# Recommender click scores: GRU, target attention, attention-gated GRU and MLP

A Trainium2 kernel in Tile, and a series of changes to it. Each change is traced through the code, then its result is given.

`gru_phase` runs 100 steps over two halves of 512 batch columns: TensorE fills PSUM gates, ScalarE applies sigmoid and tanh, VectorE and GpSimd combine states, and the transposed states go to `keys_d` while a running-maximum softmax pools them. `augru_phase` walks the same steps with the batch reordered. Indirect DMAs from the gpsimd queue bring rows into the four `rows` slots of `kp3`, `load_key` transposes them, and `half_step` alternates between the halves. `predict` turns each finished group of 128 items into scores; those of groups 1 to 7 are scattered to `early_d` and collected by `earlier_results`. Waits derived from each tile's reads and writes order the engines, and a limited number of slots per tag orders the reuse of memory.

## The inputs

The reference program's inputs, by name, type and shape:

~~~text
r_user_embedding: float32 [1024, 128]
r_item_historical_embedding: float32 [1024, 100, 128]
r_item_embedding: float32 [1024, 128]
r_mask: int32 [1024, 100]
r_sequential_length: int32 [1024]
L0_rec_gru_Wih: float32 [384, 128]
L0_rec_gru_Whh: float32 [384, 128]
L0_rec_gru_bih: float32 [384]
L0_rec_gru_bhh: float32 [384]
L0_rec_att_W0: float32 [80, 512]
L0_rec_att_b0: float32 [80]
L0_rec_att_W1: float32 [40, 80]
L0_rec_att_b1: float32 [40]
L0_rec_att_W2: float32 [1, 40]
L0_rec_att_b2: float32 [1]
L0_rec_aug_Wr: float32 [128, 256]
L0_rec_aug_br: float32 [128]
L0_rec_aug_Wu: float32 [128, 256]
L0_rec_aug_bu: float32 [128]
L0_rec_aug_Wh: float32 [128, 256]
L0_rec_aug_bh: float32 [128]
L0_rec_ph_W0: float32 [200, 640]
L0_rec_ph_b0: float32 [200]
L0_rec_ph_W1: float32 [80, 200]
L0_rec_ph_b1: float32 [80]
L0_rec_ph_W2: float32 [1, 80]
L0_rec_ph_b2: float32 [1]
~~~

## The kernel

This version passes the check below. Parts that the changes do not touch are left out, as marked.

~~~python
from contextlib import ExitStack
import concourse.bass as bass
import concourse.tile as tile
from concourse import mybir
from concourse.bass import ts
from concourse.masks import make_identity
from concourse._compat import with_exitstack
F32 = mybir.dt.float32
BF16 = mybir.dt.bfloat16
I32 = mybir.dt.int32
U8 = mybir.dt.uint8
AF = mybir.ActivationFunctionType
ALU = mybir.AluOpType
AX = mybir.AxisListType
PSUM = bass.MemoryType.PSUM
DRAM = bass.MemoryType.DRAM
P = 128
B = 1024
T = 100
HB = 512
NH = B // HB
NG = B // P
GH = HB // P
R = 32
KH = HB // R
NK = B // R
A0, A1 = 80, 40
M0, M1 = 200, 80
MC = 100
QA, QB = (2, 3), (3, 2)
# ... lines 31 to 34 left out
SC = tuple(R * b + A1 - R for b in QB)
# ... lines 36 to 39 left out
ENDS = (*range(8, 81, 8), 86, 90, 93, 96, 98, T)
G = 4
WHOLE = 1
READ = [G] * WHOLE + [2 * G] * ((T - WHOLE * G) // (2 * G))
READ += [T - sum(READ)] * (sum(READ) < T)
FIRST = [sum(READ[:q]) for q in range(len(READ))]
AHEAD = 2
GATHER = 70
EIGHTH, LEAST = 8, 96
LINES = (((0, 2, 38), (16, 8, 41)), ((0, 40, 41),))
ROOM = [
# ... lines 51 to 53 left out
ALIVE = [[min(HB, 2 * -(-r // (2 * EIGHTH))) for r in room] for room in ROOM] + [[HB] * T]
WIDTHS = [[max(LEAST, n) for n in alive] for alive in ALIVE]
FREE_BANK, EARLY_BANKS, LATE_BANKS = 6, (2, 5, 6, 0), (3, 4, 1)
PR = P // NH
BQ = B // (P // R)
HALF_TIME = T // 2
@with_exitstack
def kernel_body(ctx: ExitStack, tc: tile.TileContext, a: dict, out: bass.AP):
    nc = tc.nc
    const = ctx.enter_context(tc.tile_pool(name="const", bufs=1))
    dram = ctx.enter_context(tc.tile_pool(name="dram", bufs=1, space=DRAM))
    keys_d = [
        dram.tile([B, n * P] if q < WHOLE else [NK * P, n * R], F32, name=f"keys_d{q}")
        for q, n in enumerate(READ)
    ]
    mask_d = dram.tile([T, B], BF16, name="mask_d")
    inv_d = dram.tile([B, 2], I32, name="inv_d")
    over_d = dram.tile([1, 1], I32, name="over_d")
    att_d = [dram.tile([T, HB], F32, name=f"att_d{i}") for i in range(NH)]
    pooled_d = dram.tile([B, P], F32, name="pooled_d")
    rlen_d = dram.tile([NG, P], F32, name="rlen_d")
    part_d = dram.tile([B, M0], F32, name="part_d")
    early_d = dram.tile([B, 1], F32, name="early_d")
    def load(name, shape, src=None, dt=F32):
        t = const.tile(shape, dt, name=name)
        nc.sync.dma_start(out=t, in_=a[name] if src is None else src)
        return t
    ident = const.tile([P, P], F32, name="ident")
    item = const.tile([P, B], F32, name="item")
    hist = const.tile([P, B], F32, name="hist")
    pooled = const.tile([P, NK, R], F32, name="pooled")
    idx = const.tile([P, GH, NH * 2], I32, name="idx")
    idx_k = const.tile([P, KH, NH], I32, name="idx_k")
    idx_p = const.tile([P, HB // PR], I32, name="idx_p")
    h3 = [const.tile([P, HB], F32, name=f"h3_{i}") for i in range(NH)]
    mid = ctx.enter_context(tc.tile_pool(name="mid", bufs=2))
    kx = ctx.enter_context(tc.tile_pool(name="kx", bufs=NH))
    later = {}
    def gather(dst, src, g, i):
        nc.gpsimd.indirect_dma_start(
            out=dst,
            out_offset=None,
            in_=src,
            in_offset=bass.IndirectOffsetOnAxis(ap=idx[:, g, 2 * i : 2 * i + 1], axis=0),
        )
    rows = {}
    def load_rows(q, i, width, tiles):
        n = READ[q]
        if q < WHOLE:
            r = rows[q, i] = tiles.tile([P, GH, n * P], F32, tag="once", name="rows")
            for g in range(GH):
                gather(r[:, g, :], keys_d[q], g, i)
                yield
            return
        parts, tag = (2, "kt") if tiles is kx else (1, "rows")
        some = [
            tiles.tile([P, KH // parts, n * R], F32, tag=tag, name="rows") for _ in range(parts)
        ]
        rows[q, i] = some
        for k in range(-(-width // R)):
            part, at = divmod(k, KH // parts)
            r = some[part]
            if later.get("pace") is not None:
                nc.gpsimd.tensor_copy(r[:, at, 0:1], later["pace"])
            nc.gpsimd.indirect_dma_start(
                out=r[:, at, :],
                out_offset=None,
                in_=keys_d[q],
                in_offset=bass.IndirectOffsetOnAxis(ap=idx_k[:, k, i : i + 1], axis=0),
            )
            yield
    def all_of(steps):
        for _ in steps:
            pass
    def gru_phase(pools):
        wih = const.tile([P, 3, P], F32, name="wih")
        nc.sync.dma_start(out=wih, in_=a["wih"])
        xp = pools.enter_context(tc.tile_pool(name="xp", bufs=8))
        x_first = xp.tile([P, HB], F32, name="x")
        nc.scalar.dma_start(out=x_first, in_=a["hist_x"][0][:, :HB])
        bih = load("bih", [P, 3])
        bhh = load("bhh", [P, 3])
        x_second = xp.tile([P, HB], F32, name="x")
        nc.scalar.dma_start(out=x_second, in_=a["hist_x"][0][:, HB:])
        whh = load("whh", [P, 3, P])
        nc.sync.dma_start(out=item, in_=a["item"])
        pre = pools.enter_context(tc.tile_pool(name="pre", bufs=1))
        brz = const.tile([P, 2], F32, name="brz")
        nc.gpsimd.memset(hist, 0.0)
        table = pre.tile([P, 1], F32, name="table")
        nc.scalar.activation(table, hist[:, 0:1], AF.Sigmoid)
        wk, wkq, wq, w12, bm = [], [], [], [], []
        for i in range(NH):
            for l, n in ((wk, "wk"), (wkq, "wkq"), (wq, "wq"), (w12, "w12_")):
                l.append(const.tile([P, P], F32, name=f"{n}{i}"))
                nc.gpsimd.memset(l[i], 0.0)
            bm.append(const.tile([P, 1], F32, name=f"bm{i}"))
            nc.gpsimd.memset(bm[i], 0.0)
        s_bs = []
        for j in range(2 * NH):
            s_bs.append(const.tile([P, HB], F32, name=f"s_b{j}"))
            nc.gpsimd.memset(s_bs[j], 0.0)
        q0 = pre.tile([P, B], F32, name="q0")
        hp = pools.enter_context(tc.tile_pool(name="hp", bufs=5))
        wp = pools.enter_context(tc.tile_pool(name="wp", bufs=2))
        sp = pools.enter_context(tc.tile_pool(name="sp", bufs=2))
        kp = pools.enter_context(tc.tile_pool(name="kp", bufs=3 * NH))
        ps = pools.enter_context(tc.tile_pool(name="ps", bufs=6, space=PSUM))
        pa = pools.enter_context(tc.tile_pool(name="pa", bufs=2, space=PSUM))
        idle = wp.tile([P, HB], F32, tag="kq", name="idle", bufs=2 * NH)
        nc.vector.memset(idle, 0.0)
        for _ in range(2):
            p = pa.tile([P, HB], F32, tag="a", name="pd")
# ... lines 167 to 186 left out
        def item_part():
            for i in range(NH):
                pq = ps.tile([P, HB], F32, tag="g", name="pq")
                nc.tensor.matmul(
                    pq, lhsT=wq[i], rhs=item[:, ts(i, HB)], start=True, stop=True
                )
                nc.scalar.activation(q0[:, ts(i, HB)], pq, AF.Identity, bias=bm[i])
        def load_later():
            once = dict(tag="once")
            mask_ti = mid.tile([T, B], I32, name="mask_ti", **once)
            nc.sync.dma_start(out=mask_ti, in_=a["mask_ti"])
            nc.sync.dma_start(
                out=early_d.rearrange("(p c) o -> p (c o)", p=P), in_=hist[:, : B // P]
            )
            yield
            mask_tb = mid.tile([T, B], BF16, name="mask_tb", **once)
            nc.scalar.copy(mask_tb, mask_ti)
            nc.sync.dma_start(out=mask_d, in_=mask_tb)
            yield
            on = pre.tile([P, NK, T], U8, name="on")
            later["on"] = on
            for i in reversed(range(NH)):
                mask_i = mid.tile([P, KH, T], I32, name="mask_i", **once)
                for p in range(0, P, R):
                    nc.sync.dma_start(
                        out=mask_i[p : p + R],
                        in_=a["mask"][ts(i, HB), :].rearrange("(k r) t -> r k t", r=R),
                    )
                yield
                nc.vector.tensor_scalar(
                    on[:, ts(i, KH), :], mask_i, 1.0, None, ALU.is_equal
                )
            len_i = pre.tile([P, NG], I32, name="len_i")
            nc.sync.dma_start(out=len_i, in_=a["len_i"].rearrange("(g p) -> p g", p=P))
            step_i = pre.tile([P, T], I32, name="step_i")
            nc.gpsimd.iota(step_i, pattern=[[1, T]], base=0, channel_multiplier=0)
            ids = pre.tile([P, NG, 2], I32, name="ids")
            nc.gpsimd.iota(ids[:, :, 0], pattern=[[P, NG]], base=0, channel_multiplier=1)
            rooms = []
            for j, lines in enumerate(LINES):
                rooms.append(pre.tile([1, T], I32, name=f"room_i{j}"))
# ... lines 228 to 236 left out
            length = pre.tile([P, NG], F32, name="length")
            nc.scalar.copy(length, len_i)
            step = pre.tile([P, T], F32, name="step")
            nc.scalar.copy(step, step_i)
            own = pre.tile([P, NG], F32, name="own")
            nc.scalar.copy(own, ids[:, :, 0])
            room = []
            for j, room_i in enumerate(rooms):
                room.append(pre.tile([1, T], F32, name=f"room{j}"))
                nc.scalar.copy(room[-1], room_i)
            yield
            alive = mid.tile([P, NG, T], F32, name="alive", **once)
# ... lines 249 to 254 left out
            ones = pre.tile([P, 1], F32, name="ones")
            nc.gpsimd.memset(ones, 1.0)
            rlen = pre.tile([P, NG], F32, name="rlen")
            nc.vector.reciprocal(rlen, length)
            nc.sync.dma_start(out=rlen_d.rearrange("g p -> p g"), in_=rlen)
            len_r = mid.tile([P, B], I32, name="len_r", **once)
            nc.sync.dma_start(out=len_r, in_=a["len_i"].partition_broadcast(P))
            yield
            count = ps.tile([1, T], F32, tag="g", name="count")
# ... lines 264 to 267 left out
            over = pre.tile([1, len(LINES)], F32, name="over")
# ... lines 269 to 279 left out
            over_i = pre.tile([1, 1], I32, name="over_i")
# ... lines 281 to 283 left out
            order = mid.tile([P, B], F32, name="order", **once)
            nc.scalar.copy(order, len_r)
            yield
            row = mid.tile([P, B], F32, name="row", **once)
# ... lines 288 to 299 left out
            r3 = pre.tile([P, 1], F32, name="r3")
            quarter = pre.tile([P, 1], F32, name="quarter")
# ... lines 302 to 310 left out
            place = pre.tile([P, NG], F32, name="place")
# ... lines 312 to 319 left out
            rank = pre.tile([P, NG], F32, name="rank")
            rank_i = pre.tile([P, NG], I32, name="rank_i")
            for g in range(NG):
                above = mid.tile([P, B], F32, name="above", **once)
# ... lines 324 to 351 left out
            place_i = pre.tile([P, KH, NH, 2], I32, name="place_i")
            len_k = pre.tile([P, NK], I32, name="len_k")
# ... lines 354 to 364 left out
            last = pre.tile([P, NK], F32, name="last")
            nc.scalar.copy(last, len_k)
            column = pre.tile([P, R], F32, name="column")
            nc.vector.tensor_scalar(column, step[:, :R], quarter, None, ALU.add)
            yield
            used = pre.tile([P, NK, R], U8, name="used")
# ... lines 371 to 395 left out
        class Half:
            def __init__(self, i):
                self.i = i
                self.cols = ts(i, HB)
                self.ks = ts(i, KH)
                self.h = {}
                self.mv = self.copy = None
                self.first = {}
                self.todo = []
                self.x = {0: x_second if i else x_first}
                self.m = {}
                self.kt = {}
                self.s_bs = s_bs[i::NH]
            def load(self, t, again=False):
                if t or again:
                    x = xp.tile([P, HB], F32, name="x")
                    nc.sync.dma_start(out=x, in_=a["hist_x"][t][:, self.cols])
                    self.x[t] = x
            def load_mask(self, t):
                m = xp.tile([P, HB], BF16, name="m")
                nc.sync.dma_start(
                    out=m, in_=mask_d[t, self.cols].partition_broadcast(P)
                )
                self.m[t] = m
            def history(self, t):
                acc = hist[:, self.cols]
                x, m = self.x[t], self.m.pop(t)
                d = wp.tile([P, HB], F32, tag="kw", name="xm")
                nc.gpsimd.tensor_mul(d, x, m)
                nc.gpsimd.tensor_add(acc, acc, d)
            def gru(self, t, after_gate, after_sum):
                x = self.x[t]
                h = self.h[t - 1] if t else hist[:, self.cols]
                hn = hp.tile([P, HB], F32, tag="h", name="hn")
                self.h[t] = hn
                def gate(g, parts):
                    p = ps.tile([P, HB], F32, tag="g", name=f"ps{g}")
                    for j, (w, v) in enumerate(parts):
                        for q in range(P // R):
                            nc.tensor.matmul(
                                p[ts(q, R), :],
                                lhsT=w[:, g, ts(q, R)],
                                rhs=v,
                                start=(j == 0),
                                stop=(j == len(parts) - 1),
                            )
                    return p
                both = ((wih, x), (whh, h)) if t else ((wih, x),)
                pr = gate(0, both)
                r = wp.tile([P, HB], F32, tag="r", name="r")
# ... lines 446 to 451 left out
                u = wp.tile([P, HB], F32, tag="u", name="u")
                if t:
                    nc.vector.scalar_tensor_tensor(
                        out=u,
                        in0=ph,
                        scalar=bhh[:, 2:3],
                        in1=r,
                        op0=ALU.add,
                        op1=ALU.mult,
                    )
                else:
                    nc.vector.tensor_scalar_mul(u, r, bhh[:, 2:3])
                nc.vector.tensor_add(pi, pi, u)
                nc.scalar.activation(pi, pi, AF.Tanh, bias=bih[:, 2:3])
                nc.scalar.activation(pz, pz, AF.Sigmoid, bias=brz[:, 1:2])
                after_sum()
                d = wp.tile([P, HB], F32, tag="d", name="d")
                nc.vector.tensor_sub(d, h, pi)
                nc.vector.tensor_mul(d, pz, d)
                nc.vector.tensor_add(pi, pi, d)
                kq = wp.tile([P, HB], F32, tag="kq", name="kq", bufs=2 * NH)
                nc.vector.tensor_mul(kq, pi, item[:, self.cols])
                self.first[t] = hn, kq
                self.copy = hn, pi
            def keep(self):
                if self.copy is not None:
                    nc.scalar.copy(*self.copy)
                    self.copy = None
            def transpose(self, t):
                q, n = divmod(t, G)
                h = self.h.pop(t) if t < T - 1 else self.h[t]
                if n == 0:
                    self.kt[q] = (kx if q % 4 == 1 else kp).tile(
                        [P, KH, G, R], F32, tag="kt", name="kt"
                    )
                kt = self.kt[q]
                nc.vector.transpose(kt[:, :, n, :], h.rearrange("p (k r) -> p k r", r=R))
                if q < WHOLE:
                    to = keys_d[q][self.cols, :].rearrange(
                        "(k r) (n a c) -> n a r k c", r=R, n=G, c=R
                    )
                    for p in range(P // R):
                        nc.sync.dma_start(
                            out=to[n, p], in_=kt[p * R : (p + 1) * R, :, n, :]
                        )
                elif n == G - 1 and t < T - 1:
                    self.store(q)
            def store(self, q):
                row, part = divmod(q - WHOLE, 2)
                nc.sync.dma_start(
                    out=keys_d[WHOLE + row].rearrange("(k p) m -> p k m", p=P)[
                        :, self.ks, ts(part, G * R)
                    ],
                    in_=self.kt[q].rearrange("p k n c -> p k (n c)"),
                )
            def pool(self, count, eng):
                while count and self.todo:
                    e, n, t = self.todo.pop(0)
                    count -= t is not None
                    acc = pooled[:, self.ks, :]
                    psum = eng is nc.vector and e[1] is not None
                    w = e[psum][:, self.ks, n].unsqueeze(2).to_broadcast(acc.shape)
                    if t is None:
                        eng.tensor_mul(acc, acc, w)
                        continue
                    k = self.kt[t // G][:, :, t % G, :]
                    if t == 0:
                        eng.tensor_mul(acc, k, w)
                    else:
                        if psum:
                            d = blocked(banks["kw"])
                        else:
                            d = wp.tile([P, KH, R], F32, tag="kw", name="kw")
                        eng.tensor_mul(d, k, w)
                        eng.tensor_add(acc, acc, d)
                    if t is not None and t % G == G - 1:
                        del self.kt[t // G]
            def load_features(self):
                self.rlen = xp.tile([P, HB], F32, tag="x", name="rlen")
                nc.sync.dma_start(
                    out=self.rlen,
                    in_=rlen_d.rearrange("g p -> (g p)")[self.cols].partition_broadcast(P),
                )
                self.user = xp.tile([P, HB], F32, tag="x", name="user")
                nc.sync.dma_start(out=self.user, in_=a["user"][:, self.cols])
            def cross_features(self):
                acc = hist[:, self.cols]
                nc.gpsimd.tensor_mul(acc, acc, self.rlen)
                self.cross = xp.tile([P, HB], F32, tag="x", name="cross")
                nc.gpsimd.tensor_mul(self.cross, item[:, self.cols], acc)
            def features(self, g):
                if g == 0:
                    self.part = kp.tile([P, GH, M0], F32, tag="kt", name="part")
# ... lines 545 to 565 left out
        def blocked(t):
            return t.rearrange("p (k r) -> p k r", r=R)
# ... lines 568 to 570 left out
        def attend(t):
            p = left[t] = [pa.tile([P, HB], F32, tag="a", name="pm") for _ in halves]
            old = [half.mv if t else hist[:, half.cols] for half in halves]
            k_rows = slice(0 if t <= T else 2 * R, P)
            def pack(i, q, w, v, start, stop):
                s = ts(q, R)
                nc.tensor.matmul(p[i][s, :], lhsT=w[:, s], rhs=v, start=start, stop=stop)
            def first(i, q, j):
                if t < T:
                    w = (wk, wkq)[j][i]
                    pack(i, q, w, halves[i].first[t][j], j == 0 and q != QB[i], j == 1)
            def more(i, q):
                pack(i, q, w12[i][k_rows, :], old[i][k_rows, :], True, q == QA[i] or t >= T)
            for turn in range(2 * NH):
                i, j = divmod(turn, 2)
                for q in range(2):
                    first(i, q, j)
                if i == 0:
                    for q in range(2, P // R):
                        more((QA, QB)[j].index(q), q)
                else:
                    for q in range(2, P // R):
                        first(QB.index(q), q, j)
        blocks = [0, *ENDS]
        soft = {"stages": [], "exp": None, "j": 0}
        def take(t):
            if t < 0:
                return
            p = left.pop(t)
            rows = slice(0 if t < T else 2 * R, P)
            sums = []
            for half in halves:
                if t < T:
                    sums.append(wp.tile([P, HB], F32, name="f"))
                    nc.vector.tensor_add(sums[-1], p[half.i], q0[:, half.cols])
            for half in halves:
                half.mv = wp.tile([P, HB], F32, name="mv", bufs=4)
                to, of, bias = half.mv[rows, :], p[half.i][rows, :], bm[half.i][rows, :]
                if t < T:
                    nc.scalar.activation(to, sums[half.i], AF.Relu)
                else:
                    nc.scalar.activation(to, of, AF.Relu, bias=bias)
            s, j = t - 2, soft["j"]
            if s < 0:
                return
            for half in halves:
                nc.sync.dma_start(
                    out=s_bs[NH * (j % 2) + half.i].rearrange("(p r) f -> p r f", r=R)[
                        :, s - blocks[j], :
                    ],
                    in_=half.mv[SC[half.i] : SC[half.i] + 1, :]
                    .unsqueeze(1)
                    .to_broadcast([1, P // R, HB]),
                )
            if s == blocks[j + 1] - 1:
                softmax()
        def softmax():
# ... lines 628 to 633 left out
            e = sp.tile([P, NK, 2 * G + 1], F32, name="e", bufs=3)
# ... lines 635 to 640 left out
            top = sp.tile([P, NK], F32, name="top", bufs=3)
            den = sp.tile([P, NK], F32, name="den", bufs=3)
# ... lines 643 to 645 left out
            def scores(i):
                ks = ts(i, KH)
                if banks:
                    pt = blocked(banks["pt"])
                else:
                    pt = pa.tile([P, KH, R], F32, tag="a", name="pt")
                nc.vector.transpose(
                    pt, s_bs[NH * (j % 2) + i].rearrange("p (k r) -> p k r", r=R)
                )
                nc.vector.tensor_mul(e[:, ks, :n], pt[:, :, :n], on[:, ks, :])
            def tops():
                scores(1)
                nc.vector.tensor_reduce(top_n, e[:, :, :n], AX.X, ALU.max)
                if j:
                    nc.vector.tensor_max(top, top_n, top_old)
                    nc.vector.tensor_sub(e[:, :, n], top_old, top_n)
                    if both[1] is not None:
                        nc.vector.tensor_scalar_min(e[:, :, n], e[:, :, n], 0.0)
                nc.vector.tensor_sub(
                    e[:, :, :n], e[:, :, :n], top.unsqueeze(2).to_broadcast([P, NK, n])
                )
                soft["exp"] = exponents
            def exponents():
                nc.scalar.activation(e[:, :, :rows], e[:, :, :rows], AF.Exp)
            def sums():
                nc.vector.tensor_mul(e[:, :, :n], e[:, :, :n], on)
                nc.vector.tensor_reduce(den_n, e[:, :, :n], AX.X, ALU.add)
                if j:
                    old = sp.tile([P, NK], F32, name="old")
# ... lines 675 to 690 left out
        def stage(count=1):
            for _ in range(count):
                if soft["stages"]:
                    soft["stages"].pop(0)()
        def exponents():
            if soft["exp"] is not None:
                soft["exp"]()
                soft["exp"] = None
        def nothing():
            pass
# ... lines 701 to 703 left out
        def gather_early(n):
            for _ in range(n):
                next(more_early)
# ... lines 707 to 712 left out
            def loads():
                for half in halves:
                    for m in range(1, AHEAD + 1) if s == 0 else (AHEAD,):
                        if s + m < T:
                            half.load(s + m)
                            if s + m >= late:
                                half.load_mask(s + m)
                    if s == T - AHEAD:
                        half.load_features()
                if more_history and due == 0:
                    halves[i].load(n, again=True)
                    halves[i].load_mask(n)
            def after_gate():
                halves[1].keep()
                if s:
                    take(s - 2)
                loads()
# ... lines 730 to 764 left out
        b = [ps.tile([P, HB], F32, tag="g", name="last") for _ in range(6)]
        banks.update(e=[b[0], b[1]], kw=b[3], pt=b[2], f=[b[4], b[5]])
        features = [half.features(g) for half in halves for g in range(GH)]
        def some(*these):
            for f in these:
                next(features[f])
        gather_early(4)
        halves[1].keep()
        take(T - 2)
        attend(T - 1)
        stage(2)
        weights = soft["e"][0]
        exponents()
        some(0, 1)
        take(T - 1)
        some(0, 1)
        attend(T)
        some(2)
        for half in halves:
            half.transpose(T - 1)
        stage()
        n = ENDS[-3] - ENDS[-4] + 1
        copy = banks["e"][0][:, : NK * n].rearrange("p (k n) -> p k n", n=n)
        nc.vector.tensor_copy(copy, weights[:, :, :n])
        for half in halves:
            half.todo = [
                ((w[0], copy if w[0] is weights else None), n, t) for w, n, t in half.todo
            ]
        halves[0].pool(T, nc.gpsimd)
        halves[1].pool(1, nc.vector)
        stage()
        take(T)
        some(2)
        attend(T + 1)
        some(3, 4)
        stage()
        take(T + 1)
        exponents()
        some(3, 4)
        some(5, 6)
        for half in halves:
            half.store((T - 1) // G)
        halves[1].pool(T, nc.vector)
        stage()
        gather_early(3)
        halves[0].pool(T, nc.gpsimd)
        some(5, 6)
        some(7)
        stage(2)
        exponents()
        some(7)
        stage()
        halves[0].pool(T, nc.gpsimd)
        halves[1].pool(T, nc.vector)
        all_of(more_early)
        for half in reversed(halves):
            t = blocked(s_bs[NH * (soft["j"] % 2) + half.i])
            nc.vector.tensor_mul(t, later["used"][:, half.ks, :], pooled[:, half.ks, :])
# ... lines 823 to 826 left out
    def augru_phase(pools, widths, alive):
        qp = pools.enter_context(tc.tile_pool(name="qp3", bufs=4 * NH))
        fp = pools.enter_context(tc.tile_pool(name="fp3", bufs=NH))
        kp = pools.enter_context(tc.tile_pool(name="kp3", bufs=4))
        wp = pools.enter_context(tc.tile_pool(name="wp3", bufs=3))
        sp = pools.enter_context(tc.tile_pool(name="sp3", bufs=2))
        ps = [
            pools.enter_context(tc.tile_pool(name=f"ps3_{n}", bufs=1, space=PSUM))
            for n in range(7)
        ]
        pa = pools.enter_context(tc.tile_pool(name="pa3", bufs=1, space=PSUM))
        wr, wu, wh = later["wr"], later["wu"], later["wh"]
        keys, att, opened, resets, states = {}, {}, {}, {}, {}
        later["pace"] = None
        ring = [*LATE_BANKS, *EARLY_BANKS]
        def bank(name, n=None):
            if n is None:
                n = ring.pop(0)
                ring.append(n)
            return ps[n].tile([P, HB], F32, tag="g", name=name)
        def first_step(i):
            k = keys.pop((0, i))
            gates = []
            for j, (n, f) in enumerate((("u", AF.Sigmoid), ("h", AF.Tanh))):
                if j:
                    p = pa.tile([P, HB], F32, tag="a", name=f"p{n}")
                else:
                    p = bank(f"p{n}", FREE_BANK)
                nc.tensor.matmul(p, lhsT=later["w" + n][:, 1, :], rhs=k, start=True, stop=True)
                gate = fp.tile([P, HB], F32, name=f"first_{n}")
                nc.scalar.activation(gate, p, f, bias=later["b" + n])
                gates.append(gate)
            return gates
        def gather_weights(i):
            r = wp.tile([P, GH, P], F32, tag="att_r", name="att_r", bufs=2)
            for g in range(GH):
                gather(r[:, g, :], pooled_d, g, i)
            return r
        def weight_row(t, i, p):
            for g in range(GH):
                nc.tensor.matmul(
                    p[:, ts(g, P)],
                    lhsT=sorted_rows[i][:, g, t : t + 1].to_broadcast([P, P]),
                    rhs=ident,
                    start=True,
                    stop=True,
                )
        def first_state(i, p):
            weight_row(0, i, p)
            u, h = gates[i]
            nc.vector.tensor_mul(p, p, u)
            nc.vector.tensor_mul(h3[i], p, h)
        def first_weights(i, p):
            weight_row(1, i, p)
            at = att[1, i] = wp.tile([P, HB], F32, name="at", bufs=6)
            nc.scalar.copy(at, p)
        def store_weights(i, p):
            for g in range(GH):
                nc.tensor.transpose(p[:, ts(g, P)], sorted_rows[i][:, g, :], ident)
            rows_t = wp.tile([P, HB], F32, tag="att_t", name="att_t", bufs=2)
            nc.vector.tensor_copy(rows_t, p)
            nc.sync.dma_start(out=att_d[i], in_=rows_t[:T, :])
            load_att(2, i)
        def load_att(t, i):
            w = widths[t]
            at = wp.tile([P, HB], F32, name="at", bufs=6)
            nc.sync.dma_start(
                out=at[:, :w], in_=att_d[i][t, :w].partition_broadcast(P)
            )
            att[t, i] = at
        def load_key(t, i, n=None):
            q = max(j for j, first in enumerate(FIRST) if first <= t)
            w, m, r = widths[t], t - FIRST[q], rows[q, i]
            k = qp.tile([P, HB], F32, name="k3")
            if q < WHOLE:
                p = pa.tile([P, HB], F32, tag="a", name="pk3") if n is None else bank("pk3", n)
                for g in range(-(-w // P)):
                    nc.tensor.transpose(p[:, ts(g, P)], r[:, g, ts(m, P)], ident)
                nc.scalar.copy(k[:, :w], p[:, :w])
            else:
                w, n = -(-w // R), KH // len(r)
                for j, part in enumerate(r):
                    u = min(w - j * n, n)
                    if u > 0:
                        nc.vector.transpose(
                            k.rearrange("p (k r) -> p k r", r=R)[:, j * n : j * n + u, :],
                            part[:, :u, ts(m, R)],
                        )
            keys[t, i] = k
        def open_gates(t, i, banks=(None,) * 3):
            k = keys.pop((t, i))[:, : widths[t]]
            for m, name, n in zip((wr, wh, wu), ("pr", "ph", "pu"), banks):
                p = opened[t, i, name] = bank(name, n)[:, : widths[t]]
                nc.tensor.matmul(p, lhsT=m[:, 1, :], rhs=k, start=True, stop=False)
        def close_gate(t, i, name, m, v):
            p = opened.pop((t, i, name))
            nc.tensor.matmul(p, lhsT=m[:, 0, :], rhs=v, start=False, stop=True)
            return p
        def open_state(t, i):
            r, u, rest = resets.pop((t, i))
            ph = close_gate(t, i, "ph", wh, r)
            c = wp.tile([P, HB], F32, name="c3")[:, : widths[t]]
            nc.scalar.activation(c, ph, AF.Tanh, bias=later["bh"])
            states[i] = u, c, rest, h3[i][:, : widths[t]]
        def half_step(t, i):
            w, h = widths[t], h3[i][:, : widths[t]]
            before, after = ((t - 1, 1), (t, 1)) if i == 0 else ((t, 0), (t + 1, 0))
            if before in resets:
                open_state(*before)
            pr = close_gate(t, i, "pr", wr, h)
            pu = close_gate(t, i, "pu", wu, h)
            nc.scalar.activation(pr, pr, AF.Sigmoid, bias=later["br"])
            nc.scalar.activation(pu, pu, AF.Sigmoid, bias=later["bu"])
            state = states.pop(1 - i, None)
            if state is not None:
                nc.vector.tensor_mul(state[0], state[0], state[1])
            r = wp.tile([P, HB], F32, name="r3")[:, :w]
            nc.vector.tensor_mul(r, h, pr)
            if state is not None:
                nc.vector.tensor_sub(state[3], state[0], state[2])
            if t == 1 and i == 0:
                store_weights(0, pa.tile([P, HB], F32, tag="a", name="pw"))
                first_state(1, spare)
            elif t == 1:
                first_weights(1, spare)
            nc.vector.tensor_mul(pu, pu, att.pop((t, i))[:, :w])
            rest = wp.tile([P, HB], F32, name="rest")[:, :w]
            nc.vector.scalar_tensor_tensor(
                out=rest, in0=pu, scalar=1.0, in1=h, op0=ALU.subtract, op1=ALU.mult
            )
            later["pace"] = rest[:, 0:1]
            resets[t, i] = r, pu, rest
            if after[0] < T and (*after, "pr") not in opened:
                open_gates(*after)
            if t == 1 and i:
                store_weights(1, spare)
            if t + 2 < T:
                load_att(t + 2, i)
            if t == FIRST[1] - 1:
                load_key(t + 1, i)
            if FIRST[1] - 2 < t < T - 2:
                load_key(t + 2, i)
        def last_state(i):
            u, c, rest, h = states.pop(i)
            nc.vector.tensor_mul(u, u, c)
            nc.vector.tensor_sub(h, u, rest)
        def predict(g, last=False):
            m0, m1 = later["m0"], later["m1"]
            n = M0 // MC
            tag = "last" if last else "a"
            def of_pool(name):
                return bank(name) if last else pa.tile([P, HB], F32, tag="a", name=name)
            def rows_of(out_ap, in_ap, o, i):
                nc.gpsimd.indirect_dma_start(
                    out=out_ap,
                    out_offset=o and bass.IndirectOffsetOnAxis(ap=idx_p[:, g : g + 1], axis=0),
                    in_=in_ap,
                    in_offset=i and bass.IndirectOffsetOnAxis(ap=idx_p[:, g : g + 1], axis=0),
                )
            part = sp.tile([P, M0], F32, tag=f"part_{tag}", name="part3")
            rows_of(part, part_d, None, True)
            yield
            f0 = sp.tile([MC, n, P], F32, name="f0")
            p0 = [of_pool("p0") for _ in range(n if last else 1)]
            p0 = [p0[j if last else 0][:MC, ts(0 if last else j, P)] for j in range(n)]
            def of_part(j):
                nc.tensor.matmul(
                    p0[j], lhsT=part[:, ts(j, MC)], rhs=ident, start=True, stop=False
                )
            def of_state(j, i):
                nc.tensor.matmul(
                    p0[j][:, ts(i, PR)],
                    lhsT=m0[:, 4, ts(j, MC)],
                    rhs=h3[i][:, ts(g, PR)],
                    start=False,
                    stop=i == NH - 1,
                )
# ... lines 1004 to 1022 left out
            for j in range(n):
                nc.tensor.matmul(
                    p1, lhsT=m1[:, j, :], rhs=f0[:, j, :], start=(j == 0), stop=(j == n - 1)
                )
            yield
            f1 = sp.tile([M1, P], F32, name="f1")
            nc.scalar.activation(f1, p1, AF.Sigmoid, bias=later["c1"])
            yield
            p2 = of_pool("p2")[:, 0:1]
            nc.tensor.matmul(p2, lhsT=f1, rhs=later["m2"], start=True, stop=True)
            yield
            y = sp.tile([P, 1], F32, name="y")
            nc.scalar.activation(y, p2, AF.Sigmoid, bias=later["c2"])
            if not last:
                rows_of(early_d, y, True, None)
                return
            p = of_pool("po")[:, :BQ]
            for q in range(P // R):
                nc.tensor.matmul(
                    p[ts(q, R), :],
                    lhsT=y.to_broadcast([P, R]),
                    rhs=later["places"][q // 2][:, ts(q % 2, BQ)],
                    start=True,
                    stop=True,
                )
            all_y = later["all_y"]
# ... lines 1049 to 1053 left out
        def last_places():
            own = sp.tile([P, 1], F32, name="own3", bufs=1)
            nc.gpsimd.tensor_copy(own, idx_p[:, 0:1])
            later["places"] = []
            for i in range(NH):
                row = wp.tile([P, HB], F32, tag="att_r", name="places", bufs=2)
                nc.gpsimd.iota(
                    row,
                    pattern=[[1, HB]],
                    base=i * HB,
                    channel_multiplier=0,
                    allow_small_or_imprecise_dtypes=True,
                )
                nc.gpsimd.tensor_scalar(row, row, own, None, ALU.is_equal)
                later["places"].append(row)
        def earlier_results():
            later["all_y"] = wp.tile([P, BQ], F32, tag="att_t", name="all_y", bufs=2)
            nc.sync.dma_start(
                out=later["all_y"],
                in_=early_d.rearrange("(q c) o -> q (o c)", c=BQ)
                .unsqueeze(1)
                .to_broadcast([P // R, R, BQ]),
            )
        def gathers(q):
            for i in range(NH):
                yield from load_rows(q, i, widths[FIRST[q]], kp)
        def spread(q):
            ahead = 3 if widths[FIRST[q]] > HB // 2 else 4
            n = NH * -(-widths[FIRST[q]] // R)
            slots = NH * (FIRST[q] - (FIRST[q - 1] - 1 if q > 2 else 1) - ahead)
            done = [-(-j * n // slots) for j in range(slots + 1)]
            return [b - a for a, b in zip(done, done[1:])]
        for i in range(NH):
            load_key(0, i, (None, FREE_BANK)[i])
        gates = [first_step(i) for i in range(NH)]
        for i in range(NH):
            load_key(1, i, (FREE_BANK, None)[i])
        for to, t in later["att", 0][: G - 1]:
            nc.scalar.dma_start(out=to, in_=t)
        sorted_rows = [gather_weights(i) for i in range(NH)]
        all_of(load_rows(1, 1, widths[FIRST[1]], kp))
        for i in range(NH):
            load_key(2, i, (FREE_BANK, None)[i])
        open_gates(1, 1, EARLY_BANKS)
# ... lines 1098 to 1100 left out
        spare = bank("spare", EARLY_BANKS[-1])
        first_state(0, pa.tile([P, HB], F32, tag="a", name="first"))
        first_weights(0, spare)
        ahead, due = gathers(2), spread(2)
        jobs, final = [], None
        for t in range(1, T):
            if t + 1 in FIRST[2:-1]:
                all_of(ahead)
                ahead, due = gathers(FIRST.index(t + 1) + 1), spread(FIRST.index(t + 1) + 1)
            for i in range(NH):
                half_step(t, i)
                for _ in range(due.pop(0) if due else 0):
                    next(ahead, None)
                for n, job in enumerate(list(jobs)):
                    job[0] += 1
                    if n == 0 and job[0] > 2 * G and next(job[1], job) is job:
                        jobs.remove(job)
            left = alive[t + 1] if t + 1 < T else 0
            for g in range(1, HB // PR):
                if left <= g * PR < alive[t]:
                    jobs.append([0, predict(g)])
                    if left:
                        next(jobs[-1][1])
            if t == T - G:
                final = predict(0, last=True)
                next(final)
            if t == HALF_TIME:
                last_places()
        for _, job in jobs:
            all_of(job)
        earlier_results()
        open_state(T - 1, 1)
        next(final)
        last_state(1)
        all_of(final)
    with ExitStack() as pools, tc.manual_schedule():
        gru_phase(pools)
    def augru(n):
        with ExitStack() as pools, tc.manual_schedule():
            augru_phase(pools, WIDTHS[n], ALIVE[n])
    over = nc.values_load(over_d, min_val=0, max_val=len(LINES))
    with tc.If(over > 0) as many:
        with tc.If(over < 2) as fits:
# ... lines 1144 to 1148 left out
def _laid_out(np, r):
    def blocks(w, k):
        return w.reshape(w.shape[0], k, -1).transpose(2, 1, 0)
    def gates(w):
        return w.reshape(3, P, P).transpose(2, 0, 1)
    w = {k[len("L0_rec_") :]: v for k, v in r.items() if k.startswith("L0_rec_")}
    d = {
        "hist_x": r["r_item_historical_embedding"].transpose(1, 2, 0),
        "user": r["r_user_embedding"].T,
        "item": r["r_item_embedding"].T,
# ... lines 1159 to 1185 left out
def kernel(**inputs):
# ... lines 1187 to 1194 left out
    for name, v in laid.items():
        arrays[f"in_{name}"] = v
        args[name] = nc.dram_tensor(
            f"in_{name}", v.shape, _mybir.dt.from_np(v.dtype), kind="ExternalInput"
        ).ap()
    out = nc.dram_tensor("out_0", (B,), F32, kind="ExternalOutput").ap()
# ... lines 1201 to 1205 left out
~~~

## The check

Each version is built for the chip and then run in the instruction-level simulator with its race detector on. The run must end, and the outputs must be finite and agree with the reference within bounds. A version can fail by a data race (a PSUM bank conflict among them), a semaphore race, a deadlock, NaN or inf, wrong values, a read of memory that it has not written, or a refusal by the build. The simulator fills memory that was never written with NaN and refuses most reads of bytes that still belong to an earlier tile. Tile gives a tile its slot at its first write; tiles of one tag take their slots in the order in which the code first writes them, while other ready work may be reordered; a deadlock over slots is found when the kernel is built.

## Change 1, to the kernel above

~~~diff
--- before.py
+++ after.py
@@ -469,7 +469,7 @@
                 nc.vector.tensor_sub(d, h, pi)
                 nc.vector.tensor_mul(d, pz, d)
                 nc.vector.tensor_add(pi, pi, d)
-                kq = wp.tile([P, HB], F32, tag="kq", name="kq", bufs=2 * NH)
+                kq = wp.tile([P, HB], F32, name="kq", bufs=2 * NH)
                 nc.vector.tensor_mul(kq, pi, item[:, self.cols])
                 self.first[t] = hn, kq
                 self.copy = hn, pi
@@ -827,9 +827,9 @@
     def augru_phase(pools, widths, alive):
         qp = pools.enter_context(tc.tile_pool(name="qp3", bufs=4 * NH))
         fp = pools.enter_context(tc.tile_pool(name="fp3", bufs=NH))
-        kp = pools.enter_context(tc.tile_pool(name="kp3", bufs=4))
         wp = pools.enter_context(tc.tile_pool(name="wp3", bufs=3))
         sp = pools.enter_context(tc.tile_pool(name="sp3", bufs=2))
+        kp = pools.enter_context(tc.tile_pool(name="kp3", bufs=4))
         ps = [
             pools.enter_context(tc.tile_pool(name=f"ps3_{n}", bufs=1, space=PSUM))
             for n in range(7)
@@ -858,7 +858,7 @@
                 gates.append(gate)
             return gates
         def gather_weights(i):
-            r = wp.tile([P, GH, P], F32, tag="att_r", name="att_r", bufs=2)
+            r = wp.tile([P, GH, P], F32, name="att_r", bufs=2)
             for g in range(GH):
                 gather(r[:, g, :], pooled_d, g, i)
             return r
~~~

The change drops the explicit tags of the `kq` and `att_r` tiles, leaving the default tag, and opens pool `kp3` after `wp3` and `sp3`. Two things are to be checked: whether the default tags still put `kq` with `idle` and `att_r` with `places` in shared slots, and whether the `rows` tiles of `kp3` at their new place use only bytes that earlier tiles have released.

`idle` is created with `tag="kq"` and `bufs=2 * NH`. The edited line has `name="kq"` and no `tag=`, and such a tile's tag is its name. Both therefore draw on tag `kq` of `wp`, four slots of [128, 512] F32. In the same way `name="att_r"` yields tag `att_r`, which `places` names explicitly, with `bufs=2` on both sides and 2 KiB per partition each. The two `att_r` tiles are last used by `store_weights` at `t == 1`, and `last_places` writes its two rows at t = 50. The slots stay shared, and the second pair follows the readers of the first.

`load_rows` takes from `kp3` only tag `rows`: 16 * 256 * 4 bytes, 16 KiB per partition, in four slots. Reordering three consecutive openings permutes disjoint ranges within one total. The pools of `gru_phase` close with its `ExitStack`, and a tile's release waits for all its accesses. Inside `kp3`, block 3 starts at t = 11 and reuses the slot of `rows[1, 1]`, whose last reader, `load_key(11, 1)`, is issued at t = 9. Only released bytes are written.

Verdict: it passes the check.

Result: the version passed the check.

## Change 2, to the kernel above

~~~diff
--- before.py
+++ after.py
@@ -130,15 +130,16 @@
         nc.sync.dma_start(out=wih, in_=a["wih"])
         xp = pools.enter_context(tc.tile_pool(name="xp", bufs=8))
         x_first = xp.tile([P, HB], F32, name="x")
-        nc.scalar.dma_start(out=x_first, in_=a["hist_x"][0][:, :HB])
+        nc.sync.dma_start(out=x_first, in_=a["hist_x"][0][:, :HB])
         bih = load("bih", [P, 3])
         bhh = load("bhh", [P, 3])
         x_second = xp.tile([P, HB], F32, name="x")
-        nc.scalar.dma_start(out=x_second, in_=a["hist_x"][0][:, HB:])
+        nc.sync.dma_start(out=x_second, in_=a["hist_x"][0][:, HB:])
         whh = load("whh", [P, 3, P])
         nc.sync.dma_start(out=item, in_=a["item"])
         pre = pools.enter_context(tc.tile_pool(name="pre", bufs=1))
         brz = const.tile([P, 2], F32, name="brz")
+        nc.vector.tensor_add(brz, bih[:, 0:2], bhh[:, 0:2])
         nc.gpsimd.memset(hist, 0.0)
         table = pre.tile([P, 1], F32, name="table")
         nc.scalar.activation(table, hist[:, 0:1], AF.Sigmoid)
@@ -827,9 +828,9 @@
     def augru_phase(pools, widths, alive):
         qp = pools.enter_context(tc.tile_pool(name="qp3", bufs=4 * NH))
         fp = pools.enter_context(tc.tile_pool(name="fp3", bufs=NH))
-        kp = pools.enter_context(tc.tile_pool(name="kp3", bufs=4))
         wp = pools.enter_context(tc.tile_pool(name="wp3", bufs=3))
         sp = pools.enter_context(tc.tile_pool(name="sp3", bufs=2))
+        kp = pools.enter_context(tc.tile_pool(name="kp3", bufs=4))
         ps = [
             pools.enter_context(tc.tile_pool(name=f"ps3_{n}", bufs=1, space=PSUM))
             for n in range(7)
~~~

The change issues the loads of `x_first` and `x_second` from `nc.sync`, adds an early `tensor_add` into `brz`, and opens `kp3` after `wp3` and `sp3`. Two things are to be checked: whether `brz` holds the sum of loaded `bih` and `bhh` columns at every read, and whether the `rows` tiles of `kp3` at their new place use only bytes that earlier tiles have released.

`bih` and `bhh` are written by the DMAs in `load`, and both calls stand above the new `nc.vector.tensor_add(brz, bih[:, 0:2], bhh[:, 0:2])`. The add reads both tiles, so it waits for both DMAs. All three tiles have names of their own in `const`, so none shares a slot. The read `bias=brz[:, 1:2]` in `gru` comes later and waits for the add. No printed line of the passing kernel writes `brz`, so a line left out does; it lies after the new add, is ordered behind it as a second write of the same tile, and leaves the value that passed. `x_first` and `x_second` keep their tiles and order. The Trainium skill's page "DMA: Bandwidth & Descriptors" states that the SP and ACT queues run on the same 16 engines, and each reader waits for the completion of its own load.

Every `kp3` tile has tag `rows`, 16 KiB per partition, four slots, 64 KiB in all. `qp3` and `fp3` still open first; `wp3`, `sp3` and `kp3` then fill the same total in another order, with disjoint ranges. The earlier owners belonged to the pools that `gru_phase` closed, and their releases wait for all accesses. Block 3, begun at t = 11, reuses the slot of `rows[1, 1]`, last read by `load_key(11, 1)` at t = 9.

Verdict: it passes the check.

Result: the version passed the check.

## Change 3, to the kernel above

~~~diff
--- before.py
+++ after.py
@@ -1,4 +1,5 @@
 from contextlib import ExitStack
+from itertools import chain
 import concourse.bass as bass
 import concourse.tile as tile
 from concourse import mybir
@@ -827,9 +828,9 @@
     def augru_phase(pools, widths, alive):
         qp = pools.enter_context(tc.tile_pool(name="qp3", bufs=4 * NH))
         fp = pools.enter_context(tc.tile_pool(name="fp3", bufs=NH))
-        kp = pools.enter_context(tc.tile_pool(name="kp3", bufs=4))
         wp = pools.enter_context(tc.tile_pool(name="wp3", bufs=3))
         sp = pools.enter_context(tc.tile_pool(name="sp3", bufs=2))
+        kp = pools.enter_context(tc.tile_pool(name="kp3", bufs=4))
         ps = [
             pools.enter_context(tc.tile_pool(name=f"ps3_{n}", bufs=1, space=PSUM))
             for n in range(7)
@@ -942,6 +943,7 @@
                 nc.vector.tensor_mul(state[0], state[0], state[1])
             r = wp.tile([P, HB], F32, name="r3")[:, :w]
             nc.vector.tensor_mul(r, h, pr)
+            tick(r[:, 0:1])
             if state is not None:
                 nc.vector.tensor_sub(state[3], state[0], state[2])
             if t == 1 and i == 0:
@@ -954,7 +956,7 @@
             nc.vector.scalar_tensor_tensor(
                 out=rest, in0=pu, scalar=1.0, in1=h, op0=ALU.subtract, op1=ALU.mult
             )
-            later["pace"] = rest[:, 0:1]
+            tick(rest[:, 0:1])
             resets[t, i] = r, pu, rest
             if after[0] < T and (*after, "pr") not in opened:
                 open_gates(*after)
@@ -984,6 +986,7 @@
                     in_offset=i and bass.IndirectOffsetOnAxis(ap=idx_p[:, g : g + 1], axis=0),
                 )
             part = sp.tile([P, M0], F32, tag=f"part_{tag}", name="part3")
+            nc.gpsimd.tensor_copy(part[:, 0:1], later["pace"])
             rows_of(part, part_d, None, True)
             yield
             f0 = sp.tile([MC, n, P], F32, name="f0")
@@ -1034,7 +1037,7 @@
             y = sp.tile([P, 1], F32, name="y")
             nc.scalar.activation(y, p2, AF.Sigmoid, bias=later["c2"])
             if not last:
-                rows_of(early_d, y, True, None)
+                moves.append(lambda: rows_of(early_d, y, True, None))
                 return
             p = of_pool("po")[:, :BQ]
             for q in range(P // R):
@@ -1074,15 +1077,36 @@
                 .unsqueeze(1)
                 .to_broadcast([P // R, R, BQ]),
             )
-        def gathers(q):
-            for i in range(NH):
-                yield from load_rows(q, i, widths[FIRST[q]], kp)
-        def spread(q):
-            ahead = 3 if widths[FIRST[q]] > HB // 2 else 4
-            n = NH * -(-widths[FIRST[q]] // R)
-            slots = NH * (FIRST[q] - (FIRST[q - 1] - 1 if q > 2 else 1) - ahead)
-            done = [-(-j * n // slots) for j in range(slots + 1)]
-            return [b - a for a, b in zip(done, done[1:])]
+        def turn(t):
+            return 2 * NH * t
+        turns = [0] * turn(T)
+        moves = []
+        now = turn(1)
+        def gathers():
+            todo = []
+            for q in range(1, len(READ)):
+                halves = range(1 if q == 1 else 0, NH)
+                n = len(halves) * -(-widths[FIRST[q]] // R)
+                if q == 1:
+                    first, end = turn(1) + 1, turn(FIRST[1] - 1)
+                else:
+                    ahead = 3 if widths[FIRST[q]] > HB // 2 else 4
+                    first = turn(max(FIRST[q - 1] - 2, FIRST[1] - 1))
+                    end = turn(FIRST[q] - ahead)
+                for j in range(n):
+                    turns[first + j * (end - first) // n] += 1
+                todo += [load_rows(q, i, widths[FIRST[q]], kp) for i in halves]
+            return chain(*todo)
+        def tick(pace):
+            nonlocal now
+            later["pace"] = pace
+            if moves:
+                moves.pop(0)()
+                turns[now + 1] += turns[now]
+            else:
+                for _ in range(turns[now]):
+                    next(flow)
+            now += 1
         for i in range(NH):
             load_key(0, i, (None, FREE_BANK)[i])
         gates = [first_step(i) for i in range(NH)]
@@ -1091,7 +1115,6 @@
         for to, t in later["att", 0][: G - 1]:
             nc.scalar.dma_start(out=to, in_=t)
         sorted_rows = [gather_weights(i) for i in range(NH)]
-        all_of(load_rows(1, 1, widths[FIRST[1]], kp))
         for i in range(NH):
             load_key(2, i, (FREE_BANK, None)[i])
         open_gates(1, 1, EARLY_BANKS)
@@ -1101,16 +1124,11 @@
         spare = bank("spare", EARLY_BANKS[-1])
         first_state(0, pa.tile([P, HB], F32, tag="a", name="first"))
         first_weights(0, spare)
-        ahead, due = gathers(2), spread(2)
+        flow = gathers()
         jobs, final = [], None
         for t in range(1, T):
-            if t + 1 in FIRST[2:-1]:
-                all_of(ahead)
-                ahead, due = gathers(FIRST.index(t + 1) + 1), spread(FIRST.index(t + 1) + 1)
             for i in range(NH):
                 half_step(t, i)
-                for _ in range(due.pop(0) if due else 0):
-                    next(ahead, None)
                 for n, job in enumerate(list(jobs)):
                     job[0] += 1
                     if n == 0 and job[0] > 2 * G and next(job[1], job) is job:
@@ -1120,14 +1138,16 @@
                 if left <= g * PR < alive[t]:
                     jobs.append([0, predict(g)])
                     if left:
-                        next(jobs[-1][1])
+                        moves.append(lambda job=jobs[-1][1]: next(job))
             if t == T - G:
                 final = predict(0, last=True)
-                next(final)
+                moves.append(lambda: next(final))
             if t == HALF_TIME:
                 last_places()
         for _, job in jobs:
             all_of(job)
+        for move in moves:
+            move()
         earlier_results()
         open_state(T - 1, 1)
         next(final)
~~~

The change issues the `augru_phase` gathers and deferred `predict` steps from a new `tick`, called twice per `half_step`, and opens `kp3` later. Two things are to be checked: whether `tick`, with its carry into `turns[now + 1]`, stays in range and issues each `rows[q, i]` gather before `load_key` needs it, and whether each entry of `moves` runs while its `part` or `y` still holds its slot.

`turns` has 400 entries, and `tick` runs four times per step on indices 4 to 399. Take the list `[HB] * T` of `ALIVE`. `moves` is empty until `t == T - G`, and its single entry runs at index 388, so the carry stays in range. Block 1 is issued on indices 5 to 11 and read from t = 3, index 12. Each later block is fully issued three steps before its first step and first read two before. The gathers come in time.

In that list `left` reaches 0 only at t = 99, which appends seven unstarted jobs. `all_of(job)` runs them back to back, and each leaves its `y` scatter to `for move in moves:`, after all jobs.

Tag `y` has two slots, filled by jobs 1 and 2. Job 3's sigmoid waits for one, so its `p2` keeps the only slot of `pa3`. Job 4's `p0` waits for that, so jobs 4 and 5 keep both `part_a` slots. Job 6's `nc.gpsimd.tensor_copy` into `part` waits for one. The GpSimd queue is strict FIFO (the Trainium skill, "PSUM — Partial Sum Buffer"), and the phase is traced under `tc.manual_schedule()`, so the scatters freeing `y`, later in the code, stay behind it.

Verdict: it deadlocks.

Result: the version deadlocked.

~~~text
DeadlockException: Deadlock detected!
Tile part3_27278 (needed by I-27279, InstTensorCopy from kernel.py::989) is waiting for a slot of tag 'part_a' of pool 'sp3' (bufs=2); all of that tag's slots are held by part3_27230, part3_27254.
Tile p0_27236 (needed by I-27237, InstMatmult from kernel.py::996) is waiting for a slot of tag 'a' of pool 'pa3' (bufs=1); all of that tag's slots are held by p2_27226.
Tile y_27228 (needed by I-27229, InstActivation from kernel.py::1038) is waiting for a slot of tag 'y' (without tag= or offset=, a tile's tag is its name) of pool 'sp3' (bufs=2); all of that tag's slots are held by y_27180, y_27204.
If the tiles on a line above must be live at the same time, raise bufs= for their tag or give some of them another tag.
  line 1221, in kernel: with _tile.TileContext(nc) as tc:
~~~

## Change 4, to the kernel above

~~~diff
--- before.py
+++ after.py
@@ -827,9 +827,9 @@
     def augru_phase(pools, widths, alive):
         qp = pools.enter_context(tc.tile_pool(name="qp3", bufs=4 * NH))
         fp = pools.enter_context(tc.tile_pool(name="fp3", bufs=NH))
-        kp = pools.enter_context(tc.tile_pool(name="kp3", bufs=4))
         wp = pools.enter_context(tc.tile_pool(name="wp3", bufs=3))
         sp = pools.enter_context(tc.tile_pool(name="sp3", bufs=2))
+        kp = pools.enter_context(tc.tile_pool(name="kp3", bufs=4))
         ps = [
             pools.enter_context(tc.tile_pool(name=f"ps3_{n}", bufs=1, space=PSUM))
             for n in range(7)
@@ -880,13 +880,15 @@
             weight_row(1, i, p)
             at = att[1, i] = wp.tile([P, HB], F32, name="at", bufs=6)
             nc.scalar.copy(at, p)
-        def store_weights(i, p):
+        def store_weights(i, p, t0=0, t1=R):
+            n = t1 - t0
             for g in range(GH):
-                nc.tensor.transpose(p[:, ts(g, P)], sorted_rows[i][:, g, :], ident)
+                nc.tensor.transpose(p[:n, ts(g, P)], sorted_rows[i][:, g, t0:t1], ident)
             rows_t = wp.tile([P, HB], F32, tag="att_t", name="att_t", bufs=2)
-            nc.vector.tensor_copy(rows_t, p)
-            nc.sync.dma_start(out=att_d[i], in_=rows_t[:T, :])
-            load_att(2, i)
+            nc.vector.tensor_copy(rows_t[:n, :], p[:n, :])
+            nc.sync.dma_start(out=att_d[i][t0:t1], in_=rows_t[:n, :])
+            if t0 == 0:
+                load_att(2, i)
         def load_att(t, i):
             w = widths[t]
             at = wp.tile([P, HB], F32, name="at", bufs=6)
@@ -1080,7 +1082,8 @@
         def spread(q):
             ahead = 3 if widths[FIRST[q]] > HB // 2 else 4
             n = NH * -(-widths[FIRST[q]] // R)
-            slots = NH * (FIRST[q] - (FIRST[q - 1] - 1 if q > 2 else 1) - ahead)
+            return spread_over(n, NH * (FIRST[q] - FIRST[q - 1] + 1 - ahead))
+        def spread_over(n, slots):
             done = [-(-j * n // slots) for j in range(slots + 1)]
             return [b - a for a, b in zip(done, done[1:])]
         for i in range(NH):
~~~

The change gives `store_weights` a step range that defaults to `0` through `R`, moves part of `spread` into `spread_over`, and opens `kp3` after `wp3` and `sp3`. Two things are to be checked: whether the slot counts from `spread` issue every gather before `load_key` reads its rows, and whether every row of `att_d` that `load_att` reads has been written by `store_weights`.

`FIRST` is 0, 4, 12, 20 and so on to 92, so `spread` passes `NH * (9 - ahead)` to `spread_over` for every `q` from 2: 12 half steps with `ahead` 3, or 10 with 4. The differences of `done` sum to `n`, so all gathers fall inside them. Block 2 starts at t = 1 and ends by t = 6, while `load_key(12, i)` is issued at t = 10. Block 3 starts at t = 11 and ends by t = 16, while `load_key(20, i)` is issued at t = 18. Later blocks repeat this every 8 steps, so every gather precedes its reader.

`att_d[i]` is `[T, HB]`, 100 rows. The calls `store_weights(0, ...)` and `store_weights(1, spare)` pass no range, and a call outside the diff cannot pass the new parameters. With `t0=0, t1=R`, `n` is 32, and `out=att_d[i][t0:t1]` fills rows 0 to 31.

`half_step` calls `load_att(t + 2, i)` while `t + 2 < T`. At t = 30 it reads `att_d[0][32, :w]`, a row that was never written, broadcast to 128 partitions. Every value fetched is the simulator's NaN fill; a chip would fetch whatever the memory held.

Verdict: it produces NaN or inf.

Result: the version produced NaN or inf.

~~~text
NonfiniteError: att_d0_76 has 45568 nan elements, 100%
~~~

## Change 5, to the kernel above

~~~diff
--- before.py
+++ after.py
@@ -1,4 +1,5 @@
 from contextlib import ExitStack
+from itertools import chain
 import concourse.bass as bass
 import concourse.tile as tile
 from concourse import mybir
@@ -794,25 +795,23 @@
         halves[1].pool(1, nc.vector)
         stage()
         take(T)
-        some(2)
+        some(4)
         attend(T + 1)
-        some(3, 4)
+        some(5, 6)
         stage()
         take(T + 1)
         exponents()
-        some(3, 4)
         some(5, 6)
+        some(7)
         for half in halves:
             half.store((T - 1) // G)
         halves[1].pool(T, nc.vector)
         stage()
         gather_early(3)
         halves[0].pool(T, nc.gpsimd)
-        some(5, 6)
         some(7)
         stage(2)
         exponents()
-        some(7)
         stage()
         halves[0].pool(T, nc.gpsimd)
         halves[1].pool(T, nc.vector)
@@ -827,9 +826,9 @@
     def augru_phase(pools, widths, alive):
         qp = pools.enter_context(tc.tile_pool(name="qp3", bufs=4 * NH))
         fp = pools.enter_context(tc.tile_pool(name="fp3", bufs=NH))
-        kp = pools.enter_context(tc.tile_pool(name="kp3", bufs=4))
         wp = pools.enter_context(tc.tile_pool(name="wp3", bufs=3))
         sp = pools.enter_context(tc.tile_pool(name="sp3", bufs=2))
+        kp = pools.enter_context(tc.tile_pool(name="kp3", bufs=4))
         ps = [
             pools.enter_context(tc.tile_pool(name=f"ps3_{n}", bufs=1, space=PSUM))
             for n in range(7)
@@ -942,6 +941,7 @@
                 nc.vector.tensor_mul(state[0], state[0], state[1])
             r = wp.tile([P, HB], F32, name="r3")[:, :w]
             nc.vector.tensor_mul(r, h, pr)
+            tick(r[:, 0:1])
             if state is not None:
                 nc.vector.tensor_sub(state[3], state[0], state[2])
             if t == 1 and i == 0:
@@ -954,7 +954,7 @@
             nc.vector.scalar_tensor_tensor(
                 out=rest, in0=pu, scalar=1.0, in1=h, op0=ALU.subtract, op1=ALU.mult
             )
-            later["pace"] = rest[:, 0:1]
+            tick(rest[:, 0:1])
             resets[t, i] = r, pu, rest
             if after[0] < T and (*after, "pr") not in opened:
                 open_gates(*after)
@@ -984,6 +984,7 @@
                     in_offset=i and bass.IndirectOffsetOnAxis(ap=idx_p[:, g : g + 1], axis=0),
                 )
             part = sp.tile([P, M0], F32, tag=f"part_{tag}", name="part3")
+            nc.gpsimd.tensor_copy(part[:, 0:1], later["pace"])
             rows_of(part, part_d, None, True)
             yield
             f0 = sp.tile([MC, n, P], F32, name="f0")
@@ -1034,7 +1035,7 @@
             y = sp.tile([P, 1], F32, name="y")
             nc.scalar.activation(y, p2, AF.Sigmoid, bias=later["c2"])
             if not last:
-                rows_of(early_d, y, True, None)
+                moves.append(lambda: rows_of(early_d, y, True, None))
                 return
             p = of_pool("po")[:, :BQ]
             for q in range(P // R):
@@ -1074,15 +1075,36 @@
                 .unsqueeze(1)
                 .to_broadcast([P // R, R, BQ]),
             )
-        def gathers(q):
-            for i in range(NH):
-                yield from load_rows(q, i, widths[FIRST[q]], kp)
-        def spread(q):
-            ahead = 3 if widths[FIRST[q]] > HB // 2 else 4
-            n = NH * -(-widths[FIRST[q]] // R)
-            slots = NH * (FIRST[q] - (FIRST[q - 1] - 1 if q > 2 else 1) - ahead)
-            done = [-(-j * n // slots) for j in range(slots + 1)]
-            return [b - a for a, b in zip(done, done[1:])]
+        def turn(t):
+            return 2 * NH * t
+        turns = [0] * turn(T)
+        moves = []
+        now = turn(1)
+        def gathers():
+            todo = []
+            for q in range(1, len(READ)):
+                halves = range(1 if q == 1 else 0, NH)
+                n = len(halves) * -(-widths[FIRST[q]] // R)
+                if q == 1:
+                    first, end = turn(1) + 1, turn(FIRST[1] - 1)
+                else:
+                    ahead = 3 if widths[FIRST[q]] > HB // 2 else 4
+                    first = turn(max(FIRST[q - 1] - 2, FIRST[1] - 1))
+                    end = turn(FIRST[q] - ahead)
+                for j in range(n):
+                    turns[first + j * (end - first) // n] += 1
+                todo += [load_rows(q, i, widths[FIRST[q]], kp) for i in halves]
+            return chain(*todo)
+        def tick(pace):
+            nonlocal now
+            later["pace"] = pace
+            if moves:
+                moves.pop(0)()
+                turns[now + 1] += turns[now]
+            else:
+                for _ in range(turns[now]):
+                    next(flow)
+            now += 1
         for i in range(NH):
             load_key(0, i, (None, FREE_BANK)[i])
         gates = [first_step(i) for i in range(NH)]
@@ -1091,7 +1113,6 @@
         for to, t in later["att", 0][: G - 1]:
             nc.scalar.dma_start(out=to, in_=t)
         sorted_rows = [gather_weights(i) for i in range(NH)]
-        all_of(load_rows(1, 1, widths[FIRST[1]], kp))
         for i in range(NH):
             load_key(2, i, (FREE_BANK, None)[i])
         open_gates(1, 1, EARLY_BANKS)
@@ -1101,16 +1122,11 @@
         spare = bank("spare", EARLY_BANKS[-1])
         first_state(0, pa.tile([P, HB], F32, tag="a", name="first"))
         first_weights(0, spare)
-        ahead, due = gathers(2), spread(2)
+        flow = gathers()
         jobs, final = [], None
         for t in range(1, T):
-            if t + 1 in FIRST[2:-1]:
-                all_of(ahead)
-                ahead, due = gathers(FIRST.index(t + 1) + 1), spread(FIRST.index(t + 1) + 1)
             for i in range(NH):
                 half_step(t, i)
-                for _ in range(due.pop(0) if due else 0):
-                    next(ahead, None)
                 for n, job in enumerate(list(jobs)):
                     job[0] += 1
                     if n == 0 and job[0] > 2 * G and next(job[1], job) is job:
@@ -1120,14 +1136,16 @@
                 if left <= g * PR < alive[t]:
                     jobs.append([0, predict(g)])
                     if left:
-                        next(jobs[-1][1])
+                        moves.append(lambda job=jobs[-1][1]: next(job))
             if t == T - G:
                 final = predict(0, last=True)
-                next(final)
+                moves.append(lambda: next(final))
             if t == HALF_TIME:
                 last_places()
         for _, job in jobs:
             all_of(job)
+        for move in moves:
+            move()
         earlier_results()
         open_state(T - 1, 1)
         next(final)
~~~

The change rearranges the `some` calls that advance `features`, issues the `augru_phase` gathers and deferred `predict` steps from a new `tick`, and opens `kp3` later. Two things are to be checked: whether every generator in `features` is advanced far enough to write its rows of `part_d`, and whether `tick`, given `moves` and `turns`, issues each `rows[q, i]` gather before `load_key` needs it.

`features` holds eight generators, four per half. The printed `some` calls now advance indices 0 to 7 by 2, 2, 1, 0, 1, 2, 2 and 2 steps. Index 3, `halves[0].features(3)`, never starts, so what its left-out body writes is missing. That fault needs a run to appear; the build meets another first.

`tick` uses indices 4 to 399 of 400. For the list `[HB] * T`, `moves` is empty until `t == T - G`. Block 1 is issued on indices 5 to 11 and read from 12; later blocks end three steps ahead and are read two ahead. The gathers hold.

At t = 99 that list appends seven unstarted jobs. `all_of(job)` runs them in turn, leaving every `y` scatter to `for move in moves:`. Jobs 1 and 2 hold both `y` slots, so job 3's sigmoid waits and its `p2` keeps the one slot of `pa3`. Job 4's `p0` waits, so jobs 4 and 5 keep both `part_a` slots. Job 6's `nc.gpsimd.tensor_copy` waits for one, ahead of the scatters in the code, under `tc.manual_schedule()`, on a strict FIFO queue (the Trainium skill, "PSUM — Partial Sum Buffer").

Verdict: it deadlocks.

Result: the version deadlocked.

~~~text
DeadlockException: Deadlock detected!
Tile part3_27270 (needed by I-27271, InstTensorCopy from kernel.py::987) is waiting for a slot of tag 'part_a' of pool 'sp3' (bufs=2); all of that tag's slots are held by part3_27222, part3_27246.
Tile p0_27228 (needed by I-27229, InstMatmult from kernel.py::994) is waiting for a slot of tag 'a' of pool 'pa3' (bufs=1); all of that tag's slots are held by p2_27218.
Tile y_27220 (needed by I-27221, InstActivation from kernel.py::1036) is waiting for a slot of tag 'y' (without tag= or offset=, a tile's tag is its name) of pool 'sp3' (bufs=2); all of that tag's slots are held by y_27172, y_27196.
If the tiles on a line above must be live at the same time, raise bufs= for their tag or give some of them another tag.
  line 1219, in kernel: with _tile.TileContext(nc) as tc:
~~~

## Change 6, to the kernel above

~~~diff
--- before.py
+++ after.py
@@ -195,9 +195,6 @@
             once = dict(tag="once")
             mask_ti = mid.tile([T, B], I32, name="mask_ti", **once)
             nc.sync.dma_start(out=mask_ti, in_=a["mask_ti"])
-            nc.sync.dma_start(
-                out=early_d.rearrange("(p c) o -> p (c o)", p=P), in_=hist[:, : B // P]
-            )
             yield
             mask_tb = mid.tile([T, B], BF16, name="mask_tb", **once)
             nc.scalar.copy(mask_tb, mask_ti)
@@ -827,9 +824,9 @@
     def augru_phase(pools, widths, alive):
         qp = pools.enter_context(tc.tile_pool(name="qp3", bufs=4 * NH))
         fp = pools.enter_context(tc.tile_pool(name="fp3", bufs=NH))
-        kp = pools.enter_context(tc.tile_pool(name="kp3", bufs=4))
         wp = pools.enter_context(tc.tile_pool(name="wp3", bufs=3))
         sp = pools.enter_context(tc.tile_pool(name="sp3", bufs=2))
+        kp = pools.enter_context(tc.tile_pool(name="kp3", bufs=4))
         ps = [
             pools.enter_context(tc.tile_pool(name=f"ps3_{n}", bufs=1, space=PSUM))
             for n in range(7)
~~~

The change removes the store from `hist` into `early_d` in `load_later` and opens `kp3` after `wp3` and `sp3`. Two things are to be checked: whether the `rows` tiles of `kp3` at their new place use only bytes that earlier tiles have released, and whether every element of `early_d` that `earlier_results` reads has been written by some `predict`.

`load_rows` draws only tag `rows` from `kp3`: [128, 16, 256] F32, 16 KiB per partition, in four slots. The three reordered openings keep their total, and open pools have disjoint ranges. Tiles of `gru_phase` lie in pools that stay open at ranges of their own, such as `kx`, or in pools that its `ExitStack` closes first, and a release waits for every access. Inside `kp3`, `rows[4, 0]` takes the slot of `rows[2, 0]`: block 4 starts at t = 19, and the last reader, `load_key(19, 0)`, is issued at t = 17. The new place uses released bytes.

`early_d` is `[B, 1]`, 1024 elements. `for g in range(1, HB // PR)` creates `predict(g)` for `g` 1 to 7, and each ends in `rows_of(early_d, y, True, None)`, a scatter of 128 rows. `predict(0, last=True)` fails `if not last:` and sends its scores through `later["places"]` instead. Seven scatters name at most 896 elements.

The deleted store from `hist` covered all 1024 elements. `earlier_results` still reads `early_d` whole, repeating each element for 32 partitions. At least 128 elements, an eighth of that read, were never written and arrive as NaN; a chip would read whatever the memory held.

Verdict: it produces NaN or inf.

Result: the version produced NaN or inf.

~~~text
NonfiniteError: early_d_81 has 4096 nan elements, 12.5%
~~~
